# A change to a kernel

A Trainium2 kernel in raw Bass. Each change is traced through the code before it is run; then its result is given, and at the end why.

## The kernel

This version passes the check below. Parts that the changes do not touch are left out, as marked.

~~~python
import concourse.bass as bass
from concourse import mybir
from contextlib import ExitStack
def build_program(nc, x, src, dst, etype, w0, weights, roots, biases, gammas, betas, out,
                  h0_table, h_table, inv_dram):
    f32, f16, i32 = mybir.dt.float32, mybir.dt.float16, mybir.dt.int32
    ALU = mybir.AluOpType
    ACT = mybir.ActivationFunctionType
    AXX = mybir.AxisListType.X
    N, D = x.shape
    E = src.shape[0]
    L, R = weights.shape[0], weights.shape[1]
    P = 128
    NW = -(-N // P)
    TAIL = N - (NW - 1) * P
    NPAD = NW * P
    KT = D // P
    EP = 125
    EC = E // EP
    assert EP * EC == E
    NT = (E + NW * (P - 1)) // P
    HALF = 13
    BODY = 2 * HALF
    NG = NT // BODY
    assert NG * BODY == NT
    MT = NT + HALF
    RING = HALF
# ... lines 28 to 40 stand in the diff
    with ctx:
        def sb(name, shape, dt=f32):
            return ctx.enter_context(nc.sbuf_tensor(name, shape, dt))
        def sem(name):
            return ctx.enter_context(nc.semaphore(name))
        ident = sb("ident", [P, P])
        ones = sb("ones", [P, P])
        before = sb("before", [EP, EP])
        iota = sb("iota", [P, R * P])
        iota16 = sb("iota16", [P, NT], f16)
        zeros16 = sb("zeros16", [P, 512], f16)
        g_src = sb("g_src", [P, NT], i32)
        g_rel = sb("g_rel", [P, NT], i32)
# ... lines 54 to 60 stand in the diff
        arena = sb("arena", [P, 12800 + 6400])
        X1 = arena[:, 0:NW * D]
        expo = arena[:, 6400:6400 + CD]
        acc = arena[:, 12800:12800 + NW * D]
        inv_b = arena[:, 0:R * NPAD]
# ... lines 66 to 68 left out
        found = sb("found", [P, 2, R, P], f16)
        w0_sb = sb("w0_sb", [P, KT, D])
        w_sb = sb("w_sb", [P, KT, R, D])
        root_sb = sb("root_sb", [P, KT, D])
# ... lines 73 to 79 stand in the diff
        gap = sb("gap", [P, NW])
        sd = sb("sd", [P, NW])
        rstd = sb("rstd", [P, NW])
        nmr = sb("nmr", [P, NW])
        x_win = sb("x_win", [P, D])
        neg_node = sb("neg_node", [P, MT])
        square = hout[:, :, :].rearrange("p a b -> p (a b)")[:, 0:HALF * P]
        at = [0]
        def tmp(cols, dt=f32):
            a = arena[0:EP, at[0]:at[0] + cols]
# ... lines 90 to 103 stand in the diff
                              .rearrange("p (b s n) -> p b s n", b=2, s=SB) for k in range(2))
        slot_a, slot_b = (cells[:, (4 + k) * batch:(5 + k) * batch]
                          .rearrange("p (s n) -> p s n", s=SB) for k in range(2))
        a_i = msg[:, 0:4, :].rearrange("p a b -> p (a b)")[:, 0:NT].bitcast(i32)
        b_i = msg[:, 4:8, :].rearrange("p a b -> p (a b)")[:, 0:NT].bitcast(i32)
        c_i = msg[:, 8:12, :].rearrange("p a b -> p (a b)")[:, 0:NT].bitcast(i32)
        tot = sb("tot", [P, NW])
# ... lines 111 to 113 left out
        t_start = sb("t_start", [P, NW])
        run0 = sb("run0", [P, NW])
        cnt = sb("cnt", [P, R * NW])
        inv = sb("inv", [P, R * NW])
        inv_t = sb("inv_t", [R * NW, P])
        deg = sb("deg", [P, NW])
        deg1 = sb("deg1", [P, NW])
        deg_s = sb("deg_s", [P, NW])
        banks = [ctx.enter_context(nc.psum_tensor(f"bank{i}", [P, 512], f32)) for i in range(8)]
# ... lines 123 to 129 stand in the diff
        s_w0 = sem("s_w0")
        s_w = sem("s_w")
        s_root = sem("s_root")
        s_gb = sem("s_gb")
        s_const = sem("s_const")
        s_pool = sem("s_pool")
        s_dve = sem("s_dve")
# ... lines 137 to 139 left out
        s_sort_mm = sem("s_sort_mm")
        s_sorted = sem("s_sorted")
        s_inv = sem("s_inv")
        s_inv_t = sem("s_inv_t")
        s_inv_s = sem("s_inv_s")
        s_inv_w = sem("s_inv_w")
        s_inv_b = sem("s_inv_b")
        s_deg = sem("s_deg")
        s_degs = sem("s_degs")
        s_dis = sem("s_dis")
        s_xpad = sem("s_xpad")
        s_tp = sem("s_tp")
        s_xt = sem("s_xt")
        s_hmm = sem("s_hmm")
        s_hev = sem("s_hev")
        s_hw = [sem(f"s_hw{j}") for j in range(CW)]
# ... lines 156 to 162 left out
        s_rstd = sem("s_rstd")
        s_norm = sem("s_norm")
        s_min = sem("s_min")
        s_exp = sem("s_exp")
        s_xr = sem("s_xr")
        s_apart = sem("s_apart")
        s_h0 = sem("s_h0")
        s_lane = sem("s_lane")
        s_ab = sem("s_ab")
        s_sq = sem("s_sq")
        s_xw = sem("s_xw")
        s_rt = sem("s_rt")
        s_rx = sem("s_rx")
# ... lines 176 to 181 stand in the diff
        ACC0 = NPS
        BUF = 2
        SORT0 = SU
        block = ctx.enter_context(nc.Block())
        def cols(tensor, start, n):
            return tensor[:, bass.ds(start, n)]
        def apart(eng):
            eng.sem_inc(s_apart, 1)
        @block.sync
        def _(sp):
            for lst, at_ in ((src, src_i), (dst, dst_i), (etype, typ_i)):
                sp.dma_start(at_, lst.rearrange("(p t) -> p t", p=EP)).then_inc(s_edges, 16)
# ... lines 194 to 196 left out
            sp.wait_ge(s_xpad, 1)
            sp.dma_start(xv[0:TAIL, NW - 1, :], x[(NW - 1) * P:N, :]).then_inc(s_x, 16)
            sp.dma_start(w0_sb[:, :, :], w0.rearrange("(k p) o -> p k o", p=P)).then_inc(s_w0, 16)
# ... lines 200 to 204 left out
            def load_root(l):
# ... lines 206 to 208 left out
                sp.dma_start(bias_sb[:, :], biases[bass.ds(l, 1), :]).then_inc(s_root, 16)
            def load_affine(l):
                for v, to in ((gammas, gamma_sb), (betas, beta_sb)):
                    sp.dma_start(to[:, :], v[bass.ds(l, 1), :].to_broadcast([P, D])
                                 ).then_inc(s_gb, 16)
# ... lines 214 to 224 stand in the diff
                with sp.Fori(0, NC) as c:
                    for j in range(CW):
                        if first:
                            sp.wait_ge(s_h0, c * CW + (j + 1))
                        else:
                            sp.wait_ge(s_hev, hq * NW + c * CW + (BUF + j + 1))
                        if first:
                            sp.dma_start(h0_view[bass.ds(c * CW + j, 1), :, :]
                                         .rearrange("w p o -> (w p) o"),
                                         hout[:, j, 0:D]).then_inc(s_hw[j], 16)
                        else:
                            sp.dma_start(h_view[bass.ds(c * CW + j, 1), :, :, :]
                                         .rearrange("w p r o -> (w p) r o"),
# ... lines 238 to 243 stand in the diff
                load_weights(q)
                sp.wait_ge(s_rm, q * NW)
                load_root(q)
                store_products(q + 1, False)
                sp.wait_ge(s_xr, (q + 1) * NC)
# ... lines 249 to 255 stand in the diff
            sp.dma_start(out[(NW - 1) * P:N, :], ov[0:TAIL, NW - 1, :]).then_inc(s_out, 16)
            sp.wait_ge(s_out, (NC + 1) * 16)
        @block.gpsimd
        def _(pool):
            pool.memset(X[:, (NW - 1) * D:NW * D], 0.0).then_inc(s_xpad, 1)
# ... lines 261 to 266 left out
            pool.memset(before[:, :], 1.0).then_inc(s_pool, 1)
            pool.memset(ident[:, :], 0.0).then_inc(s_pool, 1)
            pool.wait_ge(s_pool, 1)
            pool.affine_select(out=before[:, :], in_=before[:, :], compare_op=ALU.is_gt, fill=0.0,
                               base=0, pattern=[[1, EP]], channel_multiplier=-1)
            pool.wait_ge(s_pool, 2)
# ... lines 273 to 278 stand in the diff
                    apart(pool)
                    pool.memset(acc[:, c * CD:(c + 1) * CD], 0.0).then_inc(s_zero, 1)
            def gather(q, table):
                for j in range(CW):
                    pool.wait_ge(s_hw[j], (q + 1) * (16 * NC))
                apart(pool)
                with pool.Fori(0, NG) as g:
                    for k in range(BODY):
                        if k % HALF == 0:
                            pool.wait_ge(s_idx, q * (2 * NG) + g * 2 + (k // HALF + 1))
                        pool.wait_ge(s_mm, q * NT + g * BODY + (MM0 + k + 1 - RING))
# ... lines 290 to 298 left out
            zero_sums(L)
            gather(L, h_table)
        @block.tensor
# ... lines 302 to 330 stand in the diff
                    pe.wait_ge(s_x, 32)
# ... lines 332 to 345 stand in the diff
                        pe.wait_ge(s_xw, (q - 1) * NW + g + 1)
                        for h in range(KT):
                            tp = pe.transpose(root_t_ps[:, h * P:(h + 1) * P],
                                              x_win[:, h * P:(h + 1) * P], ident[:, :])
# ... lines 350 to 362 left out
                    pe.wait_ge(s_acc, q * NT + g * BODY + (ACC0 + k + 1 - lag))
                    pe.matmul(agg_ps[k % NPS][:, 0:D], emat[:, k, :], msg[:, k % RING, :],
                              start=True, stop=True).then_inc(s_mm, 1)
            def aggregate(q, root=True):
                pe.wait_ge(s_hev, q * NW + (BUF + NW))
# ... lines 368 to 381 left out
            pe.wait_ge(s_hev, BUF + NW)
            sums = [(sa_ps[0], HB), (sa_ps[1], HB), (sb_ps[0], HB), (sb_ps[1], HB),
                    (cnt_ps, R * NW)]
            for ps, n in sums:
                mm = pe.matmul(ps[:, 0:n], zeros16[0:EP, 0:P], zeros16[0:EP, 0:n],
                               start=True, stop=False)
            mm.then_inc(s_sort_mm, SORT0)
            with pe.Fori(0, EC // SU) as i:
                for k in range(SU):
                    b, m = divmod(k, SB)
                    pe.wait_ge(s_hot, i * SU + (k + 1))
                    pe.wait_ge(s_ab, i * SU + (k + 1))
# ... lines 394 to 398 left out
                    pe.matmul(cnt_ps[:, 0:R * NW], node_hot[:, b, m, :], rw_hot[:, b, m, :],
                              start=False, stop=False).then_inc(s_sort_mm, 1)
            for ps, n in sums:
                mm = pe.matmul(ps[:, 0:n], zeros16[0:EP, 0:P], zeros16[0:EP, 0:n],
                               start=False, stop=True)
# ... lines 404 to 410 stand in the diff
                aggregate(q)
                products(q + 1, False)
            aggregate(L)
        @block.scalar
        def _(act):
# ... lines 416 to 439 stand in the diff
                act.wait_ge(s_mm, q * NT + g * BODY + (MM0 - HALF + h * HALF))
                act.copy(idx[:, h * HALF:(h + 1) * HALF],
                         cols(table, g * BODY + h * HALF, HALF)).then_inc(s_idx, 1)
            def serve_messages(q):
                with act.Fori(0, NW) as g:
                    for h in range(2):
                        copy_row_numbers(q, g, h, g_rel)
                    act.copy(x_win[:, :], cols(X, g * D, D)).then_inc(s_xw, 1)
                    act.wait_ge(s_rt, (q - 1) * NW + g + 1)
                    act.copy(xt[:, 0, :], root_t_ps[:, 0:D]).then_inc(s_rx, 1)
# ... lines 450 to 465 left out
            def root_of_variance(q):
                act.wait_ge(s_stat, q + 1)
                act.activation(sd[:, :], sd[:, :], ACT.Sqrt).then_inc(s_sd, 1)
                act.wait_ge(s_rstd, q + 1)
            def normalise(c, to):
                for j in range(CW):
                    a = act.activation(cols(to, c * CD + j * D, D), cols(acc, c * CD + j * D, D),
                                       ACT.Identity, bias=cols(nmr, c * CW + j, 1),
                                       scale=cols(rstd, c * CW + j, 1))
                a.then_inc(s_norm, 1)
# ... lines 476 to 483 stand in the diff
                    if m == 0:
                        act.wait_ge(s_lane, i * 2 + (b + 1))
                    act.wait_ge(s_sort_mm, i * SU + (SORT0 + k + 1 - SB))
                    for slot, val in ((slot_a, val_a), (slot_b, val_b)):
                        a = act.activation(slot[:, m, :], lane_hot[:, b, m, :], ACT.Copy,
# ... lines 489 to 491 left out
            act.activation(deg_s[:, :], deg1[:, :], ACT.Sqrt).then_inc(s_degs, 1)
            act.wait_ge(s_dis, 1)
            def scale_rows(c, reused):
                for j in range(CW):
                    if reused:
                        act.wait_ge(s_hw[j], c * 16)
                    act.activation(hout[:, j, 0:D], cols(acc, c * CD + j * D, D), ACT.Copy,
                                   scale=cols(dis, c * CW + j, 1)).then_inc(s_h0, 1)
            scale_rows(0, False)
            with act.Fori(1, NC) as c:
# ... lines 502 to 507 stand in the diff
                    copy_row_numbers(0, g, h, g_src)
                    edge_matrices(g * BODY + (h + 1) * HALF, (1 - h) * HALF,
# ... lines 510 to 532 stand in the diff
            with act.Fori(1, NC) as c:
                normalise(c, acc)
# ... lines 535 to 541 stand in the diff
            steps = [0]
            def done(ins, more=0):
                steps[0] += 1
                ins.then_inc(s_dve, 1)
                dve.wait_ge(s_dve, more + steps[0])
            dve.sem_inc(s_ra, 1)
            dve.wait_ge(s_edges, 48)
# ... lines 549 to 557 stand in the diff
            done(dve.tensor_scalar(val_b, t1_i, 1.0, None, ALU.add))
# ... lines 559 to 572 stand in the diff
            done(dve.tensor_scalar(n_tiles_i[:, :], misc_ps[:, 64:64 + NW], float(P - 1), None,
                                   ALU.add))
            done(dve.tensor_scalar(n_tiles_i[:, :], n_tiles_i[:, :], 7, None,
                                   ALU.arith_shift_right))
            done(dve.tensor_copy(n_tiles[:, :], n_tiles_i[:, :]))
            done(dve.tensor_tensor_scan(t_end[:, :], ones[:, 0:NW], n_tiles[:, :], 0.0,
                                        ALU.mult, ALU.add))
            done(dve.tensor_tensor(t_start[:, :], t_end[:, :], n_tiles[:, :], ALU.subtract))
# ... lines 581 to 624 stand in the diff
            dve.reciprocal(inv[:, :], inv[:, :]).then_inc(s_inv, 1)
# ... lines 626 to 631 stand in the diff
                dve.tensor_scalar(b_i[:, half], sb_ps[b][:, 0:HB], -1.0, None, ALU.add)
                done(dve.tensor_scalar(c_i[:, half], sb_ps[b][:, 0:HB], -1.0, 0.0, ALU.add,
                                       ALU.max))
            done(dve.tensor_scalar(b_i, b_i, 3, None, ALU.arith_shift_right))
            done(dve.memset(node[:, NT:MT], -1.0))
            done(dve.memset(weight[:, NT:MT], 0.0))
            done(dve.tensor_copy(node[:, 0:NT], b_i))
            done(dve.tensor_scalar(neg_node[:, :], node[:, :], -1.0, None, ALU.mult))
            done(dve.tensor_scalar(c_i, c_i, 7, LOWBITS, ALU.bitwise_and,
                                   ALU.logical_shift_left))
            done(dve.tensor_scalar(b_i, a_i, 2, None, ALU.arith_shift_right))
            done(dve.tensor_tensor(g_src[:, :], b_i, c_i, ALU.bitwise_or))
# ... lines 644 to 664 stand in the diff
                if free is not None:
                    dve.wait_ge(s_mm, free)
                dve.tensor_scalar(emat[:, k % BODY, :], iota[:, 0:P], cols(node, t, 1),
                                  cols(weight, t, 1), ALU.is_equal, ALU.mult
# ... lines 669 to 671 left out
            def add_tiles(q, g, first, root):
                for h in range(2):
                    _, wins = nc.values_load_multi_w_load_instructions(
                        win_i[0:1, bass.ds(g * BODY + h * HALF, HALF)],
                        engines=[mybir.EngineType.DVE], min_val=0, max_val=NW - 1,
                        skip_runtime_bounds_check_because="a tile's window is below NW")
                    for i in range(HALF):
                        k = h * HALF + i
                        t = g * BODY + k
                        if first:
                            dve.scalar_tensor_tensor(
                                found[:, k % 2, :, :], key_v, cols(key, t, 1),
                                inv_v[:, :, bass.ds(wins[i], 1), :]
                                .rearrange("p r w d -> p r (w d)"),
                                ALU.is_equal, ALU.mult, accum_out=cols(weight, t, 1))
                        else:
                            edge_matrix(t + HALF, k + HALF,
                                        q * NT + g * BODY + (MM0 + k + HALF + 1 - BODY))
                        dve.wait_ge(s_mm, q * NT + g * BODY + (MM0 + k + 1))
                        dve.wait_ge(s_acc, q * NT + g * BODY + (ACC0 + k))
                        a = cols(acc, wins[i] * D, D)
                        dve.tensor_tensor(a, a, agg_ps[k % NPS][:, 0:D], ALU.add
                                          ).then_inc(s_acc, 1)
                        if root and k == 16:
                            dve.wait_ge(s_rm, (q - 1) * NW + g + 1)
                            dve.wait_ge(s_acc, q * NT + g * BODY + (ACC0 + k + 1))
                            a = cols(acc, g * D, D)
# ... lines 699 to 705 stand in the diff
                        add_tiles(q, g, True, False)
                else:
                    for k in range(HALF):
                        edge_matrix(k, k, None)
                    dve.wait_ge(s_zero, q * NC)
# ... lines 711 to 721 stand in the diff
                done(dve.tensor_scalar(mean[:, :], mean[:, :], 0.5, None, ALU.mult), more)
                done(dve.tensor_tensor(gap[:, :], mean_e, mean_o, ALU.subtract), more)
                done(dve.scalar_tensor_tensor(gap[:, :], gap[:, :], 0.25, gap[:, :],
                                              ALU.mult, ALU.mult), more)
                done(dve.tensor_tensor(sd[:, :], dev_e, dev_o, ALU.add), more)
                done(dve.scalar_tensor_tensor(sd[:, :], sd[:, :], 1.0 / D, gap[:, :],
                                              ALU.mult, ALU.add), more)
                dve.tensor_scalar(sd[:, :], sd[:, :], EPS, None, ALU.add).then_inc(s_stat, 1)
                dve.wait_ge(s_sd, q + 1)
                done(dve.reciprocal(rstd[:, :], sd[:, :]), more)
                dve.scalar_tensor_tensor(nmr[:, :], mean[:, :], -1.0, rstd[:, :],
# ... lines 733 to 759 stand in the diff
                n = steps[0]
                with dve.Fori(0, NC) as c:
                    steps[0] = n
                    m = c * 3 + more
                    y = cols(acc, c * CD, CD)
                    y3 = y.rearrange("p (w d) -> p w d", w=CW)
                    xc = cols(X, c * CD, CD)
                    dve.wait_ge(s_norm, q * NC + c + 1)
                    for v, op in ((gamma_sb, ALU.mult), (beta_sb, ALU.add)):
                        done(dve.tensor_tensor(y3, y3, v[:, :].rearrange("p (w d) -> p w d", w=1)
                                               .to_broadcast([P, CW, D]), op), m)
# ... lines 771 to 798 stand in the diff
    import numpy as _np
    import concourse.bacc as _bacc
# ... lines 801 to 815 left out
    inv_dram = nc.dram_tensor("inv_dram", (r * rows // 128, 128), f32, kind="Internal").ap()
# ... lines 817 to 819 left out
~~~

## The check

Each version is built for the chip and then run in the instruction-level simulator with its race detector on. The run must end, and the outputs must be finite and agree with the reference within bounds. A version can fail by a data race, a semaphore race, a deadlock, NaN or inf, wrong values, a read of memory that it has not written, or a refusal by the build. The simulator fills memory that was never written with NaN and refuses most reads of bytes that still belong to an earlier tile.

## Change 1, to the kernel above

~~~diff
--- before.py
+++ after.py
@@ -28,13 +28,15 @@
     NPS = 4
     SB = 8
     SU = 2 * SB
-    SR = 4
+    SR = 8
     HB = NT // 2
     assert HB * 2 == NT and HB <= 512 and EC % SU == 0
     CW = 5
     NC = NW // CW
+    SLOT = (0, 1, 0, 1, 2)
     CD = CW * D
     EPS = 1e-5
+    ACT_CHUNKS = 2
     LOWBITS = 9
     LOW = 1 << LOWBITS
     ctx = ExitStack()
@@ -54,7 +56,8 @@
         node = sb("node", [P, MT])
         key = sb("key", [P, NT])
         weight = sb("weight", [P, MT])
-        win_f = sb("win_f", [P, NT])
+        win_f = sb("win_f", [1, NT])
+        win_ge = sb("win_ge", [1, NT])
         win_i = sb("win_i", [1, NT], i32)
         dis = sb("dis", [P, NW])
         X = sb("X", [P, NW * D])
@@ -73,7 +76,7 @@
         bias_sb = sb("bias_sb", [1, D])
         gamma_sb = sb("gamma_sb", [P, D])
         beta_sb = sb("beta_sb", [P, D])
-        xt = sb("xt", [P, 2, D])
+        xt = sb("xt", [P, 3, D])
         hout = sb("hout", [P, CW, R * D])
         stats = sb("stats", [P, NW, 6])
         mean = sb("mean", [P, NW])
@@ -90,14 +93,19 @@
             at[0] += cols
             return a if dt is f32 else a.bitcast(dt)
         src_i, dst_i, typ_i = tmp(EC, i32), tmp(EC, i32), tmp(EC, i32)
-        hit = src_i.bitcast(f16)[:, 0:EC]
-        run, one_row = (v.bitcast(f32) for v in (dst_i, typ_i))
         t1_i, t2_i = tmp(EC, i32), tmp(EC, i32)
-        d_hi, d_lo, val_a, val_b, rel_win = tmp(EC // 2, f16), tmp(EC), tmp(EC), tmp(EC), tmp(EC)
-        pos, pos_hi, pos_lo = tmp(EC), tmp(EC), tmp(EC)
-        tile_hot = tmp(SR * NT // 2, f16).rearrange("p (s n) -> p s n", s=SR)
+        hits = (src_i.bitcast(f16)[:, 0:EC], src_i.bitcast(f16)[:, EC:2 * EC],
+                tmp(EC // 2, f16))
+        runs = (dst_i.bitcast(f32), t2_i.bitcast(f32), tmp(EC))
+        one_row = typ_i.bitcast(f32)
+        EX = EC + SB
+        d_hi, val_a, val_b, pos = tmp(EC // 2, f16), tmp(EC), tmp(EC), tmp(EC)
+        d_lo, rel_win, pos_hi, pos_lo = tmp(EX), tmp(EX), tmp(EC), tmp(EX)
         rw_hot = tmp(SU * R * NW // 2, f16).rearrange("p (b s n) -> p b s n", b=2, s=SB)
         assert at[0] <= 12800
+        tile_hot = (arena[0:EP, 0:SR * NT // 2].bitcast(f16)
+                    .rearrange("p (s n) -> p s n", s=SR))
+        assert SR * NT // 2 <= 5 * EC
         cells = emat[0:EP, :, :].rearrange("p a b -> p (a b)").bitcast(f16)
         batch = SB * P
         lane_hot, node_hot = (cells[:, k * 2 * batch:(k + 1) * 2 * batch]
@@ -123,7 +131,7 @@
         agg_ps = banks[0:NPS]
         xt_ps = banks[0:2]
         root_t_ps, root_ps = banks[6], banks[7]
-        rel_ps = [banks[4:6], banks[6:8]]
+        rel_ps = [banks[2:4], banks[4:6], banks[6:8]]
         sa_ps, sb_ps, cnt_ps, misc_ps, inv_ps = banks[0:2], banks[2:4], banks[4], banks[5], banks[6]
         s_edges = sem("s_edges")
         s_x = sem("s_x")
@@ -176,6 +184,14 @@
         s_rm = sem("s_rm")
         s_ra = sem("s_ra")
         s_zero = sem("s_zero")
+        s_pos0 = sem("s_pos0")
+        s_rank = sem("s_rank")
+        s_ranked = sem("s_ranked")
+        s_win = sem("s_win")
+        s_decoded = sem("s_decoded")
+        s_outn = sem("s_outn")
+        s_stats = sem("s_stats")
+        s_x1 = sem("s_x1")
         s_final = sem("s_final")
         s_out = sem("s_out")
         MM0 = BODY
@@ -214,11 +230,6 @@
             load_weights(0)
             load_root(0)
             load_affine(0)
-            sp.wait_ge(s_inv_s, 1)
-            sp.dma_start(inv_dram[:, :], inv_t[:, :]).then_inc(s_inv_w, 16)
-            sp.wait_ge(s_inv_w, 16)
-            sp.dma_start(inv_b, inv_dram.rearrange("(a r) d -> a (r d)", a=1)
-                         .to_broadcast([P, R * NPAD])).then_inc(s_inv_b, 16)
             h0_view = h0_table.rearrange("(w p) o -> w p o", p=P)
             h_view = h_table.rearrange("(r w p) o -> w p r o", r=R, p=P)
             def store_products(hq, first):
@@ -238,6 +249,11 @@
                                          hout[:, j, :].rearrange("p (r o) -> p r o", r=R)
                                          ).then_inc(s_hw[j], 16)
             store_products(0, True)
+            sp.wait_ge(s_inv_s, 1)
+            sp.dma_start(inv_dram[:, :], inv_t[:, :]).then_inc(s_inv_w, 16)
+            sp.wait_ge(s_inv_w, 16)
+            sp.dma_start(inv_b, inv_dram.rearrange("(a r) d -> a (r d)", a=1)
+                         .to_broadcast([P, R * NPAD])).then_inc(s_inv_b, 16)
             store_products(1, False)
             with sp.Fori(1, L) as q:
                 sp.wait_ge(s_hmm, q * NW + (BUF + NW))
@@ -249,7 +265,10 @@
                 load_affine(q)
             ov = acc.rearrange("p (w d) -> p w d", w=NW)
             for c in range(NC):
-                sp.wait_ge(s_norm, (L + 1) * NC + c + 1)
+                if c < ACT_CHUNKS:
+                    sp.wait_ge(s_norm, (L + 1) * NC + c + 1)
+                else:
+                    sp.wait_ge(s_outn, c - ACT_CHUNKS + 1)
                 w0_, w1 = c * CW, min((c + 1) * CW, NW - 1)
                 sp.dma_start(out[w0_ * P:w1 * P, :].rearrange("(w p) d -> p w d", p=P),
                              ov[:, w0_:w1, :]).then_inc(s_out, 16)
@@ -273,6 +292,24 @@
             pool.affine_select(out=ident[:, :], in_=ident[:, :], compare_op=ALU.not_equal,
                                fill=1.0, base=0, pattern=[[-1, P]], channel_multiplier=1
                                ).then_inc(s_const, 1)
+            pool.wait_ge(s_pos0, 1)
+            pool.sem_inc(s_ranked, BUF)
+            with pool.Fori(0, NW // CW) as i:
+                for j in range(CW):
+                    pool.wait_ge(s_rank, i * CW + (j + 2))
+                    pool.wait_ge(s_ranked, i * CW + (BUF + j))
+                    pool.tensor_tensor(pos, pos, runs[SLOT[j]], ALU.add).then_inc(s_ranked, 1)
+            steps = 2
+            pool.memset(win_f[:, :], -1.0).then_inc(s_pool, 1)
+            for w in range(NW):
+                pool.wait_ge(s_pool, w * 2 + (steps + 1))
+                pool.tensor_scalar(win_ge[:, :], iota16[0:1, :], t_start[0:1, w:w + 1],
+                                   None, ALU.is_ge).then_inc(s_pool, 1)
+                pool.wait_ge(s_pool, w * 2 + (steps + 2))
+                pool.tensor_tensor(win_f[:, :], win_f[:, :], win_ge[:, :], ALU.add
+                                   ).then_inc(s_pool, 1)
+            pool.wait_ge(s_pool, steps + 1 + 2 * NW)
+            pool.tensor_copy(win_i[:, :], win_f[:, :]).then_inc(s_win, 1)
             def zero_sums(q):
                 for c in range(NC):
                     pool.wait_ge(s_xr, (q - 1) * NC + (c + 1))
@@ -302,29 +339,31 @@
         def _(pe):
             pe.wait_ge(s_const, 1)
             pe.sem_inc(s_hmm, BUF)
-            def transpose_window(hq, c, j):
-                n = hq * NW + c * CW + j
-                pe.wait_ge(s_xt, n + (BUF if j == 0 else BUF - 1))
+            def transpose_window(hq, w, first):
+                c, j = divmod(w, CW)
+                if j == 0 and not first:
+                    pe.wait_ge(s_xr, (hq - 1) * NC + (c + 1))
+                pe.wait_ge(s_xt, hq * NW + (w + (BUF if j == 0 else BUF - 1)))
                 for k in range(KT):
                     tp = pe.transpose(xt_ps[j % 2][:, k * P:(k + 1) * P],
-                                      X[:, c * CD + j * D + k * P:c * CD + j * D + (k + 1) * P],
-                                      ident[:, :])
+                                      X[:, w * D + k * P:w * D + (k + 1) * P], ident[:, :])
                 tp.then_inc(s_tp, 1)
-            def multiply_window(hq, c, j, first):
-                n = hq * NW + c * CW + j
-                pe.wait_ge(s_xt, n + (BUF + 1))
-                pe.wait_ge(s_hev, n + (BUF if j == 0 else BUF - 1))
-                xk = [xt[:, j % 2, k * P:(k + 1) * P] for k in range(KT)]
+            def multiply_window(hq, w, first):
+                s = SLOT[w % CW]
+                pe.wait_ge(s_xt, hq * NW + (w + BUF + 1))
+                pe.wait_ge(s_hev, hq * NW + (w + BUF - 1))
+                xk = [xt[:, s, k * P:(k + 1) * P] for k in range(KT)]
                 if first:
                     for k in range(KT):
-                        mm = pe.matmul(rel_ps[j % 2][0][:, 0:D], xk[k], w0_sb[:, k, :],
+                        mm = pe.matmul(rel_ps[s][0][:, 0:D], xk[k], w0_sb[:, k, :],
                                        start=(k == 0), stop=(k == KT - 1))
                 else:
                     for h in range(2):
                         for k in range(KT):
-                            mm = pe.matmul(rel_ps[j % 2][h][:, :], xk[k],
-                                      w_sb[:, k, 2 * h:2 * h + 2, :].rearrange("p r o -> p (r o)"),
-                                      start=(k == 0), stop=(k == KT - 1))
+                            mm = pe.matmul(rel_ps[s][h][:, :], xk[k],
+                                           w_sb[:, k, 2 * h:2 * h + 2, :]
+                                           .rearrange("p r o -> p (r o)"),
+                                           start=(k == 0), stop=(k == KT - 1))
                 mm.then_inc(s_hmm, 1)
             def products(hq, first):
                 if first:
@@ -332,14 +371,11 @@
                     pe.wait_ge(s_w0, 16)
                 else:
                     pe.wait_ge(s_w, hq * (16 * KT))
-                for c in range(NC):
-                    if not first:
-                        pe.wait_ge(s_xr, (hq - 1) * NC + c + 1)
-                    transpose_window(hq, c, 0)
-                    for j in range(CW):
-                        if j + 1 < CW:
-                            transpose_window(hq, c, j + 1)
-                        multiply_window(hq, c, j, first)
+                transpose_window(hq, 0, first)
+                for w in range(NW):
+                    if w + 1 < NW:
+                        transpose_window(hq, w + 1, first)
+                    multiply_window(hq, w, first)
             def tile_products(q, g, root):
                 for k in range(BODY):
                     if root and k == 3:
@@ -404,7 +440,7 @@
             mm.then_inc(s_sorted, 1)
             pe.wait_ge(s_inv, 1)
             pe.transpose(inv_ps[0:R * NW, 0:P], inv[:, :], ident[:, :]).then_inc(s_inv_t, 1)
-            pe.wait_ge(s_dis, 1)
+            pe.wait_ge(s_decoded, 1)
             aggregate(0, False)
             products(1, False)
             with pe.Fori(1, L) as q:
@@ -416,24 +452,21 @@
             act.sem_inc(s_xt, BUF)
             act.sem_inc(s_hev, BUF)
             def copy_transpose(hq, c, j):
-                n = hq * NW + c * CW + j
-                act.wait_ge(s_tp, n + 1)
-                act.wait_ge(s_hmm, n + (BUF if j == 0 else BUF - 1))
-                act.copy(xt[:, j % 2, :], xt_ps[j % 2][:, 0:D]).then_inc(s_xt, 1)
+                act.wait_ge(s_tp, hq * NW + c * CW + (j + 1))
+                act.wait_ge(s_hmm, hq * NW + c * CW + (BUF + j - 1))
+                act.copy(xt[:, SLOT[j % CW], :], xt_ps[j % CW % 2][:, 0:D]).then_inc(s_xt, 1)
             def copy_products(hq, c, j, first):
-                n = hq * NW + c * CW + j
-                act.wait_ge(s_hmm, n + (BUF + 1))
+                ps = rel_ps[SLOT[j]]
+                act.wait_ge(s_hmm, hq * NW + c * CW + (BUF + j + 1))
                 if first:
-                    act.copy(cols(acc, c * CD + j * D, D), rel_ps[j % 2][0][:, 0:D]
-                             ).then_inc(s_hev, 1)
+                    act.copy(cols(acc, c * CD + j * D, D), ps[0][:, 0:D]).then_inc(s_hev, 1)
                 else:
                     act.wait_ge(s_hw[j], (hq * NC + c) * 16)
-                    act.copy(hout[:, j, 0:2 * D], rel_ps[j % 2][0][:, :])
-                    act.copy(hout[:, j, 2 * D:4 * D], rel_ps[j % 2][1][:, :]).then_inc(s_hev, 1)
-            def copy_chunk(hq, c, first=False):
-                copy_transpose(hq, c, 0)
+                    act.copy(hout[:, j, 0:2 * D], ps[0][:, :])
+                    act.copy(hout[:, j, 2 * D:4 * D], ps[1][:, :]).then_inc(s_hev, 1)
+            def copy_chunk(hq, c, first=False, last=False):
                 for j in range(CW):
-                    if j + 1 < CW:
+                    if not (last and j == CW - 1):
                         copy_transpose(hq, c, j + 1)
                     copy_products(hq, c, j, first)
             def copy_row_numbers(q, g, h, table):
@@ -476,8 +509,10 @@
             def exponentials(q, c):
                 act.wait_ge(s_min, (q - 1) * NC + c + 1)
                 act.activation(expo, expo, ACT.Exp).then_inc(s_exp, 1)
-            with act.Fori(0, NC) as c:
+            copy_transpose(0, 0, 0)
+            with act.Fori(0, NC - 1) as c:
                 copy_chunk(0, c, True)
+            copy_chunk(0, NC - 1, True, last=True)
             with act.Fori(0, EC // SU) as i:
                 for k in range(SU):
                     b, m = divmod(k, SB)
@@ -502,6 +537,7 @@
                 scale_rows(c, True)
             for j in range(CW):
                 act.wait_ge(s_hw[j], 16 * NC)
+            act.wait_ge(s_decoded, 1)
             edge_matrices(0, 0, 0, False)
             with act.Fori(0, NG) as g:
                 for h in range(2):
@@ -510,23 +546,27 @@
                                   g * 2 + (h + 1), True)
             root_of_variance(0)
             normalise(0, X)
-            with act.Fori(1, NC) as c:
+            normalise(1, X)
+            copy_transpose(1, 0, 0)
+            with act.Fori(2, NC) as c:
                 normalise(c, X)
-                copy_chunk(1, c - 1)
-            copy_chunk(1, NC - 1)
+                copy_chunk(1, c - 2)
+            copy_chunk(1, NC - 2)
+            copy_chunk(1, NC - 1, last=True)
             with act.Fori(1, L) as q:
                 serve_messages(q)
                 root_of_variance(q)
                 normalise(0, acc)
                 normalise(1, acc)
                 exponentials(q, 0)
+                copy_transpose(q + 1, 0, 0)
                 with act.Fori(2, NC) as c:
                     normalise(c, acc)
                     exponentials(q, c - 1)
                     copy_chunk(q + 1, c - 2)
                 exponentials(q, NC - 1)
                 copy_chunk(q + 1, NC - 2)
-                copy_chunk(q + 1, NC - 1)
+                copy_chunk(q + 1, NC - 1, last=True)
             serve_messages(L)
             root_of_variance(L)
             normalise(0, acc)
@@ -535,7 +575,7 @@
                 exponentials(L, c - 1)
             exponentials(L, NC - 1)
             root_of_variance(L + 1)
-            with act.Fori(0, NC) as c:
+            with act.Fori(0, ACT_CHUNKS) as c:
                 normalise(c, acc)
         @block.vector
         def _(dve):
@@ -549,9 +589,9 @@
             dve.wait_ge(s_const, 1)
             done(dve.tensor_scalar(t1_i, dst_i, 7, None, ALU.arith_shift_right))
             dve.tensor_copy(d_hi, t1_i)
-            done(dve.scalar_tensor_tensor(rel_win, typ_i, float(NW), t1_i, ALU.mult, ALU.add))
+            done(dve.scalar_tensor_tensor(rel_win[:, 0:EC], typ_i, float(NW), t1_i, ALU.mult, ALU.add))
             done(dve.tensor_scalar(t1_i, dst_i, P - 1, None, ALU.bitwise_and))
-            dve.tensor_copy(d_lo, t1_i)
+            dve.tensor_copy(d_lo[:, 0:EC], t1_i)
             done(dve.tensor_scalar(t1_i, t1_i, 3, None, ALU.logical_shift_left))
             done(dve.tensor_scalar(t2_i, src_i, LOWBITS, None, ALU.arith_shift_right))
             done(dve.tensor_tensor(t1_i, t1_i, t2_i, ALU.bitwise_or))
@@ -559,14 +599,20 @@
             done(dve.tensor_scalar(t2_i, src_i, LOW - 1, 2, ALU.bitwise_and,
                                    ALU.logical_shift_left))
             done(dve.tensor_tensor(t2_i, t2_i, typ_i, ALU.bitwise_or))
+            dve.memset(d_lo[:, EC:EX], 0.0)
+            dve.memset(rel_win[:, EC:EX], 0.0)
+            dve.memset(pos_lo[:, EC:EX], 0.0)
             done(dve.tensor_copy(val_a, t2_i))
             done(dve.memset(one_row, 1.0))
-            with dve.Fori(0, NW) as w:
-                c = dve.tensor_scalar(hit, d_hi, iota[0:EP, bass.ds(w, 1)], None,
-                                      ALU.is_equal, ALU.add, accum_out=tot[0:EP, bass.ds(w, 1)])
-                c.then_inc(s_dve, 1)
-                dve.wait_ge(s_dve, w + (steps[0] + 1))
+            with dve.Fori(0, NW // CW) as i:
+                for j in range(CW):
+                    w = i * CW + j
+                    dve.tensor_scalar(hits[SLOT[j]], d_hi, iota[0:EP, bass.ds(w, 1)], None,
+                                      ALU.is_equal, ALU.add, accum_out=tot[0:EP, bass.ds(w, 1)]
+                                      ).then_inc(s_dve, 1)
+                    dve.wait_ge(s_dve, w + (steps[0]))
             steps[0] += NW
+            dve.wait_ge(s_dve, steps[0])
             done(dve.memset(pos, 0.0))
             dve.sem_inc(s_tot, 1)
             dve.wait_ge(s_base, 1)
@@ -581,44 +627,63 @@
             done(dve.scalar_tensor_tensor(run0[0:EP, :], t_start[0:EP, :], float(P),
                                           misc_ps[0:EP, 0:NW], ALU.mult, ALU.add))
             done(dve.tensor_scalar(run0[0:EP, :], run0[0:EP, :], -1.0, None, ALU.add))
-            n0 = steps[0]
-            with dve.Fori(0, NW) as w:
-                steps[0] = n0
-                m = w * 4
-                done(dve.tensor_scalar(hit, d_hi, iota[0:EP, bass.ds(w, 1)], None,
-                                       ALU.is_equal), m)
-                done(dve.tensor_tensor_scan(run, one_row, hit, run0[0:EP, bass.ds(w, 1)],
-                                            ALU.mult, ALU.add), m)
-                done(dve.tensor_tensor(run, run, hit, ALU.mult), m)
-                done(dve.tensor_tensor(pos, pos, run, ALU.add), m)
-            steps[0] = n0 + 4 * NW
+            dve.sem_inc(s_pos0, 1)
+            def hit_row(w, slot):
+                return dve.tensor_scalar(hits[slot], d_hi, iota[0:EP, bass.ds(w, 1)], None,
+                                         ALU.is_equal)
+            dve.sem_inc(s_rank, 1)
+            done(hit_row(0, 0))
+            with dve.Fori(0, NW // CW) as i:
+                before_body = i * (2 * CW) + steps[0]
+                for j in range(CW):
+                    w = i * CW + j
+                    run, hit = runs[SLOT[j]], hits[SLOT[j]]
+                    dve.wait_ge(s_ranked, w + (BUF - 1))
+                    dve.wait_ge(s_dve, before_body + 2 * j)
+                    dve.tensor_tensor_scan(run, one_row, hit, run0[0:EP, bass.ds(w, 1)],
+                                           ALU.mult, ALU.add).then_inc(s_dve, 1)
+                    dve.wait_ge(s_rank, w + 1)
+                    hit_row(w + 1, SLOT[(j + 1) % CW]).then_inc(s_dve, 1)
+                    dve.wait_ge(s_dve, before_body + (2 * j + 1))
+                    dve.tensor_tensor(run, run, hit, ALU.mult).then_inc(s_rank, 1)
+            steps[0] += 2 * NW
+            dve.wait_ge(s_ranked, BUF + NW)
             done(dve.tensor_copy(t1_i, pos))
             done(dve.tensor_scalar(t2_i, t1_i, 7, None, ALU.arith_shift_right))
             done(dve.tensor_copy(pos_hi, t2_i))
             done(dve.tensor_scalar(t2_i, t1_i, P - 1, None, ALU.bitwise_and))
-            done(dve.tensor_copy(pos_lo, t2_i))
+            done(dve.tensor_copy(pos_lo[:, 0:EC], t2_i))
             def spread(v, t, n):
                 return (v[:, bass.ds(t, SB)].rearrange("p (s n) -> p s n", n=1)
                         .to_broadcast([EP, SB, n]))
             def lanes(n):
                 return (iota16[0:EP, 0:n].rearrange("p (s n) -> p s n", s=1)
                         .to_broadcast([EP, SB, n]))
+            def lane_part(b, t):
+                dve.tensor_tensor(lane_hot[:, b, :, :], lanes(P), spread(pos_lo, t, P),
+                                  ALU.is_equal).then_inc(s_lane, 1)
+            def node_part(b, t):
+                dve.tensor_tensor(node_hot[:, b, :, :], lanes(P), spread(d_lo, t, P),
+                                  ALU.is_equal)
+            def window_part(b, t):
+                dve.tensor_tensor(rw_hot[:, b, :, :], lanes(R * NW),
+                                  spread(rel_win, t, R * NW), ALU.is_equal)
+            parts = {3: lane_part, 5: node_part, 6: window_part}
+            for part in parts.values():
+                part(0, 0)
             with dve.Fori(0, EC // SU) as i:
                 for b in range(2):
                     t = i * SU + b * SB
-                    dve.wait_ge(s_sort_mm, i * SU + (SORT0 + b * SB - SB))
-                    dve.tensor_tensor(lane_hot[:, b, :, :], lanes(P), spread(pos_lo, t, P),
-                                      ALU.is_equal).then_inc(s_lane, 1)
-                    dve.tensor_tensor(node_hot[:, b, :, :], lanes(P), spread(d_lo, t, P),
-                                      ALU.is_equal)
-                    dve.tensor_tensor(rw_hot[:, b, :, :], lanes(R * NW),
-                                      spread(rel_win, t, R * NW), ALU.is_equal)
                     for m in range(SB):
                         k = b * SB + m
                         dve.wait_ge(s_sort_mm, i * SU + (SORT0 + k + 1 - SR))
                         dve.tensor_scalar(tile_hot[:, k % SR, :], iota16[0:EP, :],
                                           pos_hi[:, bass.ds(t + m, 1)], None,
                                           ALU.is_equal).then_inc(s_hot, 1)
+                        if m == 3:
+                            dve.wait_ge(s_sort_mm, i * SU + (SORT0 + b * SB))
+                        if m in parts:
+                            parts[m](1 - b, t + SB)
             dve.wait_ge(s_sorted, 1)
             done(dve.tensor_copy(cnt[:, :], cnt_ps[:, 0:R * NW]))
             done(dve.tensor_scalar(inv[:, :], cnt[:, :], 1.0, None, ALU.max))
@@ -626,6 +691,12 @@
             done(dve.tensor_reduce(deg[:, :], cnt[:, :].rearrange("p (r w) -> p w r", r=R),
                                    AXX, ALU.add))
             dve.tensor_scalar(deg1[:, :], deg[:, :], 1.0, None, ALU.max).then_inc(s_deg, 1)
+            dve.wait_ge(s_degs, 1)
+            done(dve.reciprocal(deg_s[:, :], deg_s[:, :]))
+            dve.scalar_tensor_tensor(dis[:, :], deg[:, :], 0.0, deg_s[:, :],
+                                     ALU.is_gt, ALU.mult).then_inc(s_dis, 1)
+            dve.wait_ge(s_inv_t, 1)
+            dve.tensor_copy(inv_t[:, :], inv_ps[0:R * NW, 0:P]).then_inc(s_inv_s, 1)
             for b in range(2):
                 half = slice(b * HB, (b + 1) * HB)
                 dve.tensor_copy(a_i[:, half], sa_ps[b][:, 0:HB])
@@ -644,21 +715,10 @@
             done(dve.tensor_scalar(a_i, a_i, 3, None, ALU.bitwise_and))
             dve.scalar_tensor_tensor(g_rel[:, :], a_i, float(NPAD), g_src[:, :],
                                      ALU.mult, ALU.add)
-            done(dve.scalar_tensor_tensor(key[:, :], a_i, float(P), node[:, 0:NT],
-                                          ALU.mult, ALU.add))
-            dve.wait_ge(s_inv_t, 1)
-            dve.tensor_copy(inv_t[:, :], inv_ps[0:R * NW, 0:P]).then_inc(s_inv_s, 1)
-            dve.wait_ge(s_degs, 1)
-            done(dve.reciprocal(deg_s[:, :], deg_s[:, :]))
-            dve.scalar_tensor_tensor(dis[:, :], deg[:, :], 0.0, deg_s[:, :],
-                                     ALU.is_gt, ALU.mult).then_inc(s_dis, 1)
-            done(dve.memset(win_f[:, :], -1.0))
-            with dve.Fori(0, NW) as w:
-                dve.scalar_tensor_tensor(win_f[:, :], iota16[:, :], t_start[:, bass.ds(w, 1)],
-                                         win_f[:, :], ALU.is_ge, ALU.add).then_inc(s_dve, 1)
-                dve.wait_ge(s_dve, w + (steps[0] + 1))
-            steps[0] += NW
-            done(dve.tensor_copy(win_i[:, :], win_f[0:1, :]))
+            dve.scalar_tensor_tensor(key[:, :], a_i, float(P), node[:, 0:NT],
+                                     ALU.mult, ALU.add).then_inc(s_decoded, 1)
+            dve.wait_ge(s_decoded, 1)
+            dve.wait_ge(s_win, 1)
             dve.wait_ge(s_h0, NW)
             dve.memset(acc, 0.0).then_inc(s_acc, ACC0)
             def edge_matrix(t, k, free):
@@ -699,7 +759,7 @@
                             dve.tensor_tensor(a, a, root_ps[:, 0:D], ALU.add
                                               ).then_inc(s_ra, 1)
                             dve.wait_ge(s_ra, (q - 1) * NW + g + 2)
-            def messages(q, first):
+            def messages(q, first, last=False):
                 if first:
                     dve.wait_ge(s_inv_b, 16)
                     with dve.Fori(0, NG) as g:
@@ -711,11 +771,19 @@
                     apart(dve)
                     with dve.Fori(0, NW) as g:
                         add_tiles(q, g, False, True)
-                    with dve.Fori(NW, NG) as g:
+                    if last:
+                        with dve.Fori(NW, NW + NC) as g:
+                            add_tiles(q, g, False, False)
+                            xc = cols(X, (g - NW) * CD, CD)
+                            dve.tensor_tensor(xc, xc, cols(X1, (g - NW) * CD, CD), ALU.add
+                                              ).then_inc(s_x1, 1)
+                    with dve.Fori(NW + NC if last else NW, NG) as g:
                         add_tiles(q, g, False, False)
-            def statistics(w, more):
-                done(dve.bn_stats(stats[:, bass.ds(w, 1), :].rearrange("p w s -> p (w s)"),
-                                  cols(acc, w * D, D)), more)
+                    if last:
+                        dve.wait_ge(s_x1, NC)
+            def statistics(w):
+                return dve.bn_stats(stats[:, bass.ds(w, 1), :].rearrange("p w s -> p (w s)"),
+                                    cols(acc, w * D, D))
             def scales(q, more):
                 mean_e, dev_e, mean_o, dev_o = (stats[:, :, k] for k in (1, 2, 4, 5))
                 done(dve.tensor_tensor(mean[:, :], mean_e, mean_o, ALU.add), more)
@@ -733,27 +801,31 @@
                                          ALU.mult, ALU.mult).then_inc(s_rstd, 1)
             messages(0, True)
             dve.wait_ge(s_acc, ACC0 + NT)
-            n0 = steps[0]
-            with dve.Fori(0, NW) as w:
-                steps[0] = n0
-                done(dve.scalar_tensor_tensor(cols(acc, w * D, D), cols(acc, w * D, D),
-                                              cols(dis, w, 1), cols(X, w * D, D),
-                                              ALU.mult, ALU.add), w * 2)
-                statistics(w, w * 2)
-            steps[0] = n0 + 2 * NW
+            with dve.Fori(0, NC) as c:
+                for j in range(CW):
+                    w = c * CW + j
+                    dve.scalar_tensor_tensor(cols(acc, w * D, D), cols(acc, w * D, D),
+                                             cols(dis, w, 1), cols(X, w * D, D),
+                                             ALU.mult, ALU.add).then_inc(s_dve, 1)
+                dve.wait_ge(s_dve, c * CW + (steps[0] + CW))
+                for j in range(CW):
+                    st = statistics(c * CW + j)
+                st.then_inc(s_stats, 1)
+            steps[0] += NW
+            dve.wait_ge(s_stats, NC)
             scales(0, 0)
             with dve.Fori(0, NC) as c:
                 dve.wait_ge(s_norm, c + 1)
                 dve.tensor_copy(cols(X1, c * CD, CD), cols(X, c * CD, CD)).then_inc(s_xr, 1)
             def relational(q, more, last=False):
-                messages(q, False)
+                messages(q, False, last)
                 dve.wait_ge(s_acc, q * NT + (ACC0 + NT))
                 apart(dve)
-                n = steps[0]
-                with dve.Fori(0, NW) as w:
-                    steps[0] = n
-                    statistics(w, w + more)
-                steps[0] = n + NW
+                with dve.Fori(0, NC) as c:
+                    for j in range(CW):
+                        st = statistics(c * CW + j)
+                    st.then_inc(s_stats, 1)
+                dve.wait_ge(s_stats, q * NC + NC)
                 scales(q, more)
                 dve.wait_ge(s_gb, q * 32)
                 apart(dve)
@@ -771,28 +843,34 @@
                     dve.tensor_scalar(expo, y, 0.0, None, ALU.min).then_inc(s_min, 1)
                     dve.wait_ge(s_exp, (q - 1) * NC + c + 1)
                     done(dve.scalar_tensor_tensor(y, y, 0.0, expo, ALU.max, ALU.add), m)
-                    dve.scalar_tensor_tensor(xc, y, -1.0, xc, ALU.add, ALU.add
-                                             ).then_inc(s_xr, 1)
-                    if last:
-                        dve.wait_ge(s_xr, q * NC + c + 1)
-                        dve.tensor_tensor(y, xc, cols(X1, c * CD, CD), ALU.add
-                                          ).then_inc(s_final, 1)
-                        dve.wait_ge(s_final, c * (CW + 1) + 1)
+                    if not last:
+                        dve.scalar_tensor_tensor(xc, y, -1.0, xc, ALU.add, ALU.add
+                                                 ).then_inc(s_xr, 1)
+                    else:
+                        dve.scalar_tensor_tensor(y, y, -1.0, xc, ALU.add, ALU.add
+                                                 ).then_inc(s_final, 1)
+                        dve.wait_ge(s_final, c + 1)
                         for j in range(CW):
-                            dve.bn_stats(stats[:, bass.ds(c * CW + j, 1), :]
-                                         .rearrange("p w s -> p (w s)"),
-                                         cols(acc, c * CD + j * D, D)).then_inc(s_final, 1)
-                        dve.wait_ge(s_final, c * (CW + 1) + (CW + 1))
+                            st = statistics(c * CW + j)
+                        st.then_inc(s_stats, 1)
                 steps[0] = n + 3 * NC
             n0 = steps[0]
-            per_layer = NW + 7 + 3 * NC
+            per_layer = 7 + 3 * NC
             with dve.Fori(1, L) as q:
                 steps[0] = n0
                 relational(q, (q - 1) * per_layer)
                 assert steps[0] == n0 + per_layer
             steps[0] = n0 + (L - 1) * per_layer
             relational(L, 0, last=True)
+            dve.wait_ge(s_stats, (L + 2) * NC)
             scales(L + 1, 0)
+            dve.wait_ge(s_rstd, L + 2)
+            for c in range(ACT_CHUNKS, NC):
+                for w in range(c * CW, (c + 1) * CW):
+                    a = dve.tensor_scalar(acc[:, w * D:(w + 1) * D], acc[:, w * D:(w + 1) * D],
+                                          rstd[:, w:w + 1], nmr[:, w:w + 1],
+                                          ALU.mult, ALU.add)
+                a.then_inc(s_outn, 1)
 _INS = ['x', 'src', 'dst', 'edge_type_4', 'L0_gnn_W', 'L1_gnn_weights', 'L1_gnn_roots',
         'L1_gnn_biases', 'L1_gnn_ln_gamma', 'L1_gnn_ln_beta']
 def kernel(**inputs):
~~~

### Trace

1. Hunks in order.
- Constants: `SR` 4→8, `SLOT`, `ACT_CHUNKS`.
- `win_f` becomes `[1, NT]`, `win_ge` is new, `xt` gets 3 slots.
- Arena temporaries: three `hits`, three `runs`, padded `d_lo`, `rel_win`, `pos_lo`; `tile_hot` laid over arena columns from 0.
- `rel_ps` becomes three bank pairs, 2:4, 4:6, 6:8. Eight new semaphores.
- SP: `inv_dram` store and broadcast after `store_products(0, True)`; output waits split.
- Pool: rank accumulation and window table.
- PE: products pipelined across chunks; `s_dis` wait becomes `s_decoded`.
- ACT: matching copies, `last` flags, `s_decoded` wait, two final chunks.
- DVE: pipelined hits and ranking, earlier one-hots, moved `dis`/`inv_t`, batched statistics, X+X1 precomputed, final normalise of three chunks.

2. Sizes. `2 * D` fills a 512 bank, so D=256, KT=2; `NW * D` = 6400 gives NW=25, NC=5, CD=1280, and two relation pairs give R=4. EC=800, E=100000, NT=806, NG=31 fit every assert, though the inputs are not printed. Temporaries: 14·800+24+800=12024 ≤ 12800. `tile_hot` takes 8·806/2=3224 ≤ 4000.

3. SBUF space. Bytes per partition: arena 76800, X 25600, `hout` 20480, `emat` and `msg` 13312 each (inferred, their lines are left out), weights 12288, g_src, g_rel, key, win_f, win_ge, win_i 19344, node, weight, neg_node 9828, constants 6208, `xt` 3072, bias and affine 3072, `found` 2048, `x_win` 1024, small ones about 3.5 KB. That is near 209900. The Trainium skill leaves about 208 KiB, 212992, so about 3 KB remain, enough for modest padding. It fits, narrowly.

4. Does the `tot` loop overwrite a live hit? It issues w, then waits `w + (steps[0])`, that is, for w-1. Op w+1 reuses a slot last written at w-1 or earlier. After the loop `steps[0] += NW` and a wait cover the rest. `src_i` under `hits` was last read before, under `done`.

5. Ranking. `s_ranked` starts at 2 by Pool, `s_rank` at 1 by DVE. w=0: the scan waits `s_ranked` 1 and `s_dve` for hit 0; `hit_row(1)` waits `s_rank` 1; the multiply waits for the scan, lifting `s_rank` to 2; Pool waits 2 and `s_ranked` 2, then adds. w=12 (j=2, slot 0): the scan waits `s_ranked` 13, so adds 0..10 are done; slot 0 was last used at w=10. `hit_row(13)` goes to slot 1, whose reader multiply 11 is covered by `s_rank` 13. w=24 (slot 2): last used at 19; its extra `hit_row(25)` reads `iota` column 25 of 512. DVE then waits `s_ranked` 27, all 25 adds. `s_dve` advanced 50, as does `steps`. No cycle.

6. Window table. Visible `s_pool` increments number 2; lines 261 to 266 are left out, but the following wait for 1 fits `before` being first. The memset makes 3. For w=0 the compare waits 3, the add 4; at w=24, 51 and 52; the copy waits 53 = 2+1+50. `t_start` was finished before `s_pos0`. Everything sits on partition 0, so one Q7 core, with a wait for each dependence; the operands are SBUF, legal for Pool. -1 plus the number of starts ≤ t is the old formula. DVE waits `s_win` before loading `win_i`.

7. Does `tile_hot` hit live data? It covers src, dst, typ, t1 and the first 24 columns of t2. `runs[1]` is t2, but Pool finished by `s_ranked` 27, and `pos_lo` was copied from t2 under `done`. `one_row` is dead by then.

8. One-hot prefetch. Initial parts write batch 0 and lift `s_lane` to 1. At i=0, b=0, m=3, DVE waits `s_sort_mm` 16, then fills half 1 and `s_lane` is 2, as ACT wants for b=1. At i=20, b=1, it waits 16+320+8: tiles through 327 are done, so half 0 has no reader left, ACT included. Node and window parts precede `tile_hot` m=7, so `s_hot` of the next batch implies them. Last, i=49, b=1: t+SB=800 reads columns 800..807 of the padded tensors, memset before. The extra half-0 write ends before `s_decoded`, which ACT awaits ahead of `edge_matrices`. Tile slot k%8 waits for tile k-8. No circular wait: tile k needs only k-8 from the others.

9. Products. For w=2, `xt_ps` bank 0 waits copies through w-2; for w=5 (j=0) bank 0 was used at w=4, and the wait `w + BUF` covers copy 4. ACT writes `xt` slot with `s_hmm` through w-2; slots repeat at distance 2 or more. Multiply waits `s_hev` through w-2, likewise enough for `rel_ps`. Order T(w+1), M(w) against CT(w+1), CP(w) closes without a cycle: CT(w+1) needs only M(w-1). At w=24 `last` skips the absent transpose.

10. Can prefetching the next chunk deadlock? PE's T(5) needs `s_xr` for chunk 1 ahead of M(4). ACT performs `normalise(2)` and `exponentials(q, 1)` before `copy_chunk(q + 1, 0)`, so DVE can reach chunk 1. At the end `exponentials(q, NC - 1)` precedes `copy_chunk(q + 1, NC - 2)`. For layer 1, both first normalises precede the copies. It progresses.

11. Banks. Pair 2:4 overlaps `agg_ps`, but `products` follows `s_xr`, after all aggregate adds; aggregation follows the full `s_hev`. During the first product only banks 2, 4, 6 and 0, 1 are written, not `misc_ps` 5. `sa_ps`/`sb_ps` reads end before `s_decoded`, which PE awaits before aggregating. `inv_ps` 6 is read before that too.

12. Moved waits. `inv_b` overwrites the arena after `s_inv_s`, itself after `s_sorted`. `store_products(0)` needs `s_h0`, from `s_dis`, which no longer depends on decoding; no cycle with `s_inv_b`. `msg` under a_i, b_i, c_i is safe: gathers need `s_idx`, which ACT issues after `s_decoded`, set by the last reader `key`.

13. Statistics. Layer 0: each chunk waits its five adds before `bn_stats`; `s_stats` reaches 5. Layer q waits 5q+5; the final stage waits 5(L+2). Seven `done` calls in `scales` plus 3·NC match `per_layer`.

14. X += X1 in groups 25..29 of the last layer: does ACT still read X? DVE at g=24 waited `s_rm` for window 24, whose root product follows the `x_win` copy. So reads are over. `s_x1` is then awaited at NC. `s_xr` ends at L·NC, the largest value printed waits ask. The regrouped sum alters rounding only.

15. Output. ACT handles chunks 0, 1; DVE 2..4 after `s_rstd` L+2. SP awaits `s_outn` 1..3 and `s_norm` (L+1)·NC+1, 2. Disjoint columns, every count reachable.

16. Weighing. No fault met on the printed lines. The riskiest new access is the prefetch into the other one-hot half, closed by `dve.wait_ge(s_sort_mm, i * SU + (SORT0 + b * SB))`; leftover risk lies in the narrow SBUF margin and hidden Pool lines. A pass is forecast.

Verdict before the run: it passes the check (chance of passing: 84 in 100).

### Result

The version passed the check.

## Why change 1 passed

A near version failed with a data race:

~~~text
RaceCondition: Single-core race (core 0)
WRITE(arena) without proper synchronization with prior op WRITE(arena) which is DVE instruction #21, but this WRITE is only synchronized with DVE instructions through #20.
[cut]
~~~

From that version to this one:

~~~diff
--- before.py
+++ after.py
@@ -608,5 +608,5 @@
                 for j in range(CW):
                     w = i * CW + j
-                    dve.tensor_scalar(hits[j % 2], d_hi, iota[0:EP, bass.ds(w, 1)], None,
+                    dve.tensor_scalar(hits[SLOT[j]], d_hi, iota[0:EP, bass.ds(w, 1)], None,
                                       ALU.is_equal, ALU.add, accum_out=tot[0:EP, bass.ds(w, 1)]
                                       ).then_inc(s_dve, 1)
~~~

One place easily broken is the `tot` loop, which now keeps one compare in flight. It issues compare w, then `dve.wait_ge(s_dve, w + (steps[0]))`, which proves only compares up to w-1 complete. Compare w+1 therefore starts with w possibly still writing, so neighbours need different `hits` buffers, including across a `Fori` trip.

`SLOT = (0, 1, 0, 1, 2)` gives this. Within a trip neighbours differ, and the last, j=4, uses slot 2 before the next trip's j=0 uses slot 0. Compare 5 writes slot 0, last written by compare 2; compare 4 used slot 2.

The near version had `hits[j % 2]`. With `CW = 5`, j=4 and the next trip's j=0 both take slot 0, so compares 4 and 5 write the same arena bytes with compares proved complete only through 3. The message says so: a WRITE(arena) against DVE #21, synchronized only through #20. The pair is likely compares 4 and 5, since the message does not map its numbers to w, but only that index differs.

The rule behind the message: an overlapping DVE write needs a wait or an explicit drain that covers the earlier one. The old loop waited for every compare before the next.

On a chip. No chip run of this version is shown, and a pass in the simulator leaves that open.

The trace in hindsight. The forecast was right. Step 4 covers the place where the near version failed: it read the wait as covering w-1 and found that each slot was "last written at w-1 or earlier", though it did not write out the seam from j=4 to the next j=0. One detail of step 8 is false: "tile k needs only k-8 from the others" overlooks the wait at `m == 3` for the whole previous batch, which the tiles at m=4, 5 and 6 follow, so they also need k-5, k-6 and k-7; these are earlier tiles, so there is still no cycle. The pass settles the narrow SBUF total of step 3, which rested on inferred `emat` and `msg` sizes, and, for the simulator, the `s_pool` count of step 6, which rested on left-out Pool lines. Step 16 ranked the one-hot prefetch as riskiest; the near version's run shows the `hits` rotation was a tight spot too.

To carry over. When a loop stops waiting for its latest instruction and rotates buffers instead, check the last slot of one trip against the first slot of the next: with an odd trip of 5, `j % 2` repeats a slot there.
